# A change to a kernel

A Trainium2 kernel in raw Bass. Each change is traced through the code before it is run; then its result is given, and at the end why.

## The inputs

From the reference program:

~~~python
kernel_name = 'mk_xattn_ffn_d2_seqx_r4_1f1418'
~~~

The reference program's inputs, by name, type and shape:

~~~text
x: float32 [8, 256, 512]
ctx_2048: float32 [8, 256, 512]
mask_BxS2_ff1: float32 [8, 256]
L0_xattn_Wq: float32 [512, 512]
L0_xattn_bq: float32 [512]
L0_xattn_Wk: float32 [512, 512]
L0_xattn_bk: float32 [512]
L0_xattn_Wv: float32 [512, 512]
L0_xattn_bv: float32 [512]
L0_xattn_Wqf: float32 [64, 32]
L0_xattn_Wkf: float32 [64, 32]
L0_xattn_Wo: float32 [512, 512]
L0_xattn_bo: float32 [512]
L0_ffn_w_gate: float32 [1664, 512]
L0_ffn_w_up: float32 [1664, 512]
L0_ffn_w_down: float32 [512, 1664]
L1_xattn_wq: float32 [512, 2048]
L1_xattn_wk: float32 [512, 512]
L1_xattn_wv: float32 [512, 512]
L1_xattn_wo: float32 [2048, 512]
L1_xattn_wk_ctx: float32 [512, 512]
L1_xattn_wv_ctx: float32 [512, 512]
L1_xattn_q_norm_w: float32 [128]
L1_xattn_k_norm_w: float32 [128]
L1_ffn_gate_w: float32 [2048, 512]
L1_ffn_gate_b: float32 [2048]
L1_ffn_val_w: float32 [2048, 512]
L1_ffn_val_b: float32 [2048]
L1_ffn_out_w: float32 [512, 2048]
L1_ffn_out_b: float32 [512]
~~~

## The kernel

This version passes the check below. Parts that the changes do not touch are left out, as marked.

~~~python
from contextlib import ExitStack
import numpy as np
import concourse.bass as bass
from concourse import mybir
F32 = mybir.dt.float32
F32R = mybir.dt.float32r
BF16 = mybir.dt.bfloat16
ALU = mybir.AluOpType
ACT = mybir.ActivationFunctionType
AX = mybir.AxisListType
P = 128
B, S, D = 8, 256, 512
TB = S // P
NT = B * TB
KC = D // P
# ... lines 16 to 27 left out
def flat(t3):
    return t3[:, :, :].rearrange("p a b -> p (a b)")
def pair_matmul(pe, out, terms):
    n = 3 * len(terms)
    k = 0
    for (lh, ll), (rh, rl) in terms:
        for a, b in ((lh, rh), (lh, rl), (ll, rh)):
            mm = pe.matmul(out, a, b, start=(k == 0), stop=(k == n - 1))
            k += 1
    return mm
class Tensors:
# ... lines 39 to 46 left out
    def sem(self, name):
        self.semaphores.append(self.nc.alloc_semaphore(f"{self.phase}_{name}"))
        return self.semaphores[-1]
    def sems(self, prefix, names):
        return {n: self.sem(f"{prefix}_{n}") for n in names.split()}
# ... lines 52 to 56 left out
class TernaryWeights:
    def __init__(self, t, name, raw_dram, out_dram, w_scale, magic):
# ... lines 59 to 63 left out
        self.inv, self.magic = t.sb(name + "_inv", [P, 3]), magic
        self.loaded, self.abs_done, self.summed, self.full, self.scaled, self.rounded, self.capped, self.ternary, self.stored = (
            t.sem(f"{name}_{n}") for n in "loaded abs_done summed full scaled rounded capped ternary stored".split())
# ... lines 67 to 76 left out
    def add_up(self, dve, c, first):
# ... lines 78 to 80 left out
        else:
            dve.wait_ge(self.summed, c)
            dve.tensor_tensor(self.total[:, :], self.total[:, :], self.part[:, :], ALU.add).then_inc(self.summed, 1)
# ... lines 84 to 87 left out
    def scales(self, dve, ps):
        dve.wait_ge(self.full, 1)
        dve.tensor_scalar(self.w_scale[:, :], ps[:, 0:3], 1.0 / (P * self.chunks * self.width), Q_EPS, ALU.mult, ALU.max).then_inc(self.scaled, 1)
        dve.wait_ge(self.scaled, 1)
        dve.reciprocal(self.inv[:, :], self.w_scale[:, :]).then_inc(self.scaled, 1)
    def round(self, act, c, j, first):
# ... lines 94 to 97 left out
        act.activation(self.raw[:, j, :], self.raw[:, j, :], ACT.Identity, bias=self.magic[:, :], scale=self.inv[:, j:j + 1]).then_inc(self.rounded, 1)
# ... lines 99 to 106 left out
def linear_attention_phase(nc, d, stack, w_scales):
    t = Tensors(nc, stack, "a")
    wq, wk, wv, wo = (t.pair(n, [P, KC, D]) for n in ("wq", "wk", "wv", "wo"))
# ... lines 110 to 114 left out
    stage = t1.raw[:, :, :].rearrange("p a b -> p (a b)")[:, 0:NST * 2 * D].rearrange("p (i n) -> p i n", i=NST)
    ones = t.sb("ones", [P, P])
    bqk = t.sb("bqk", [P, 2, KC])
    bv = t.sb("bv", [P, D])
    bo = t.sb("bo", [P, D])
    ident = t.sb("ident", [P, P])
# ... lines 121 to 123 left out
    x_ln = t.sb("x_ln", [P, TB, D])
    x_res = t.sb("x_res", [P, TB, D])
# ... lines 126 to 130 left out
    rows = t.sb("rows", [P, TB, D])
# ... lines 132 to 141 left out
    area = [t.ps(f"ps{i}", [P, 1024]) for i in range(4)]
    full = t.sems("full", "xnT kT o0 o1 qT oT kf0 kf1 y v qfa qfb kv")
    hi = t.sems("hi", "xnT oT ctx")
    done = t.sems("done", "xnT kT o qT oT kf y v qfa qfb kv ctx")
    loaded = t.sems("loaded", "const feat x ctx res mask " + " ".join(f"stage{i}" for i in range(NST)))
    init_done, half_ready, feat_zero = t.sem("init_done"), t.sem("half_ready"), t.sem("feat_zero")
    split_hi, split_lo = t.sem("split_hi"), t.sem("split_lo")
    ln_stats, ln_mom, ln_var, ln_rstd, xn_ready = (t.sem(n) for n in ("ln_stats", "ln_mom", "ln_var", "ln_rstd", "xn_ready"))
    den_done, rden_done, res_ready, stored = (t.sem(n) for n in ("den_done", "rden_done", "res_ready", "stored"))
# ... lines 151 to 167 left out
    with nc.Block() as block:
        @block.sync
        def _(sp):
            sp.dma_start(x_ln[:, :, :], x_b[0]).then_inc(loaded["x"], 16)
            sp.dma_start(ctx_raw[:, :, :], d["ctxT"][0]).then_inc(loaded["ctx"], 16)
            for c in range(NCH):
                if c == 2:
                    for dst, src in ((ident[:, :], d["ident"]), (bqk[:, 0, :], d["bq"]), (bqk[:, 1, :], d["bk"]),
                                     (bv[:, :], row_bcast(d["bv"], D)), (bo[:, :], row_bcast(d["bo"], D))):
# ... lines 177 to 185 left out
                src = weights[c // 2][0][:, (c % 2) * 2 * D:(c % 2 + 1) * 2 * D]
                sp.dma_start(stage[:, c % NST, :], src).then_inc(loaded[f"stage{c % NST}"], 16)
            def weights_of(b, k):
                front = k < B
                if k == 0:
                    sp.wait_ge(split_lo, NCH)
                for tw in both:
# ... lines 193 to 195 left out
                    elif k > 0:
                        sp.wait_ge(tw.abs_done, 3 * b)
                    if front:
                        tw.load(sp, b if k < TWC else b - TWC)
            def turn(b, k):
                front, back, prep = parts(k)
                if prep:
# ... lines 203 to 207 left out
                if prep:
                    sp.wait_ge(done["kf"], 2 * (b + 1))
                    sp.dma_start(mask_b[:, :], d["mask"][b + 1]).then_inc(loaded["mask"], 16)
                if back:
                    sp.wait_ge(done["y"], b)
                    sp.dma_start(xw_b[b - 1], x_res[:, :, :]).then_inc(stored, 16)
                if front:
                    if back:
                        sp.wait_ge(stored, 16 * b)
                    sp.dma_start(x_res[:, :, :], x_b[b]).then_inc(loaded["res"], 16)
# ... lines 218 to 222 left out
        def _(pe):
            def transposes(ps, rows):
                for c in range(KC):
                    for tt in range(TB):
                        mm = pe.transpose(ps[:, c * S + tt * P:c * S + tt * P + P], rows[:, tt, c * P:c * P + P], ident[:, :])
                return mm
            def project_T(ps, w, xT):
                for c in range(KC):
                    mm = pair_matmul(pe, ps[:, c * S:c * S + S],
                                     [([w[z][:, k, c * P:c * P + P] for z in range(2)], [xT[z][:, k, :] for z in range(2)])
                                      for k in range(KC)])
                return mm
            def project_rows(ps, xT, w):
                for tt in range(TB):
                    mm = pair_matmul(pe, ps[:, tt * D:tt * D + D],
                                     [([xT[z][:, k, tt * P:tt * P + P] for z in range(2)], [w[z][:, k, :] for z in range(2)])
                                      for k in range(KC)])
                return mm
# ... lines 241 to 243 left out
            def k_features(tt, ps):
                for c in range(KC):
                    mm = pe.matmul(ps[:, c * 256:c * 256 + 256], kT[:, c, tt * P:tt * P + P], feat[:, 1, :], start=True, stop=True)
                return mm
            def q_features(ps, first_pair):
                for j in range(4):
                    pr = first_pair + j
                    mm = pe.matmul(ps[:, j * S:j * S + S], feat[:, 0, (pr % 2) * P:(pr % 2) * P + P], qT[:, pr // 2, :], start=True, stop=True)
                return mm
            def key_values():
                for pr in range(PAIRS):
                    for tt in range(TB):
                        mm = pe.matmul(per_pair(area[2], pr), kf[:, tt, pr * P:pr * P + P], v[:, tt, 2 * pr:2 * pr + 2, :],
                                       start=(tt == 0), stop=(tt == TB - 1))
                return mm
            def outputs(tt):
                for pr in range(PAIRS):
                    mm = pe.matmul(per_pair(area[2 + tt], pr), qf[:, pr, tt * P:tt * P + P], kv[:, pr, :], start=True, stop=True)
                return mm
            def turn(b, k):
                front, back, _ = parts(k)
                if front:
# ... lines 266 to 284 left out
                if front:
# ... lines 286 to 292 left out
                if front:
# ... lines 294 to 303 left out
                if front:
# ... lines 305 to 322 left out
        def _(act):
            def ctx_hi(b, first):
# ... lines 325 to 327 left out
                act.copy(ctxT[0][:, :, :], ctx_raw[:, :, :]).then_inc(hi["ctx"], 1)
            ctx_hi(0, True)
            def weight_hi(c):
                w = weights[c // 2][1][0]
                act.wait_ge(loaded[f"stage{c % NST}"], 16 * (c // NST + 1))
                act.copy(w[:, 2 * (c % 2):2 * (c % 2) + 2, :], stage[:, c % NST, :].rearrange("p (k n) -> p k n", k=2)).then_inc(split_hi, 1)
# ... lines 334 to 341 left out
            def turn(b, k):
                front, back, prep = parts(k)
                if back:
# ... lines 345 to 347 left out
                    for h in range(2):
                        src = per_bank(area[2])[64 * h:64 * h + 64].rearrange("p k (r c) -> p k r c", r=4)
                        for bank in range(2):
                            ins = act.copy(kv[64 * h:64 * h + 64, 4 * bank:4 * bank + 4, HW * h:HW * h + HW],
                                           src[:, bank, :, HW * h:HW * h + HW])
                    ins.then_inc(done["kv"], 1)
                if front:
# ... lines 355 to 357 left out
                    act.copy(flat(xnT[0]), area[0][:, :]).then_inc(hi["xnT"], 1)
# ... lines 359 to 364 left out
                    for c in range(KC):
                        ins = act.activation(kT[:, c, :], area[1][:, c * S:c * S + S], ACT.Identity, bias=bqk[:, 1, c:c + 1])
# ... lines 367 to 378 left out
                    for c in range(KC):
                        ins = act.activation(qT[:, c, :], area[0][:, c * S:c * S + S], ACT.Identity, bias=bqk[:, 0, c:c + 1])
                    ins.then_inc(done["qT"], 1)
                if back:
# ... lines 383 to 385 left out
                    act.copy(flat(oT[0]), area[2][:, :]).then_inc(hi["oT"], 1)
                if front and back:
                    weights_pass(t0, b, k, (2,))
                    weights_pass(t1, b, k, range(3))
                if prep:
                    ctx_hi(b + 1, False)
                if front:
# ... lines 393 to 402 left out
        def _(pool):
# ... lines 404 to 409 left out
            def rstd_of(b):
                pool.wait_ge(ln_mom, b + 1)
                pool.tensor_tensor(var[:, :], moments[:, :, 1], eps[:, :], ALU.add).then_inc(ln_var, 1)
# ... lines 413 to 417 left out
            def res_bias(b):
                pool.wait_ge(loaded["res"], 16 * (b + 1))
                for tt in range(TB):
                    ins = pool.tensor_tensor(x_res[:, tt, :], x_res[:, tt, :], bo[:, :], ALU.add)
                ins.then_inc(res_ready, 1)
# ... lines 423 to 426 left out
            def turn(b, k):
                front, _, prep = parts(k)
                if prep:
                    rstd_of(b + 1)
                    ctx_lo(b + 1)
                if front:
# ... lines 433 to 435 left out
        def _(dve):
# ... lines 437 to 447 left out
            def normalise(b, first, after_rows):
# ... lines 449 to 453 left out
                for tt in range(TB):
                    ins = dve.tensor_scalar(xn[:, tt, :], x_ln[:, tt, :], moments[:, tt, 0:1], rstd[:, tt:tt + 1],
                                            ALU.subtract, ALU.mult)
# ... lines 457 to 467 left out
            def lo_part(step, dst, ps, n):
                dve.wait_ge(hi[step], n)
                dve.tensor_tensor(dst[1], ps, f32(dst[0]), ALU.subtract).then_inc(done[step], 1)
            def turn(b, k):
                front, back, prep = parts(k)
# ... lines 473 to 476 left out
                if front:
# ... lines 478 to 481 left out
                if back:
                    for tt in range(TB):
                        heads = per_bank(area[2 + tt]).rearrange("p k (h c) -> p k h c", c=HW)
                        dve.wait_ge(full[f"o{tt}"], b)
                        if tt == 0 and front:
                            dve.wait_ge(full["xnT"], b + 1)
                        if tt == 0 and not front:
                            dve.wait_ge(full["oT"], b - 1)
                        dve.tensor_scalar(den[:, tt, :].rearrange("p (k h) -> p k h", k=2), heads[:, :, :, HD0], 1e-8, None, ALU.add).then_inc(den_done, 1)
# ... lines 491 to 493 left out
                        dve.tensor_tensor(o_rows[:, tt, :].rearrange("p (k h e) -> p k h e", k=2, e=HD0), heads[:, :, :, 0:HD0],
                                          rden[:, tt, :].rearrange("p (k h) -> p k h", k=2).unsqueeze(3).broadcast_to([P, 2, 8, HD0]),
                                          ALU.mult).then_inc(done["o"], 1)
                if prep:
# ... lines 498 to 505 left out
                if front:
# ... lines 507 to 509 left out
                    for tt, a in ((0, 3), (1, 1)):
                        dve.wait_ge(full[f"kf{tt}"], b + 1)
                        dve.tensor_scalar(kf[:, tt, :], area[a][:, :], 0.0, mask_b[:, tt:tt + 1], ALU.max, ALU.mult).then_inc(done["kf"], 1)
                if prep:
# ... lines 514 to 517 left out
                if back:
                    dve.wait_ge(full["y"], b)
                    dve.wait_ge(res_ready, b)
                    dve.tensor_tensor(x_res[:, :, :], area[2][:, :].rearrange("p (t n) -> p t n", t=TB), x_res[:, :, :],
                                      ALU.add).then_inc(done["y"], 1)
                if front:
                    dve.wait_ge(full["v"], b + 1)
                    for tt in range(TB):
                        ins = dve.tensor_tensor(v[:, tt, :, 0:HD0], area[0][:, tt * D:tt * D + D].rearrange("p (h e) -> p h e", e=HD0),
                                                bv[:, :].rearrange("p (h e) -> p h e", e=HD0), ALU.add)
# ... lines 528 to 537 left out
def ffn_phase(nc, d, stack, phase, width, biased, ternary, src, dst, w_scale):
    t = Tensors(nc, stack, phase)
    HC = width // P
# ... lines 541 to 543 left out
    w_down = t.sb("w_down", [P, HC, D], BF16)
    ident = t.sb("ident", [P, P])
    ident_b = t.sb("ident_b", [P, P], BF16)
    consts = t.sb("consts", [P, 3])
    half, eps, magic = (consts[:, i:i + 1] for i in range(3))
    carrier = t.sb("carrier", [P, 1])
    if biased:
        gate_b, up_b, down_b = t.sb("gate_b", [P, width]), t.sb("up_b", [P, width]), t.sb("down_b", [P, D])
    x_ln, x_res, xn, xq_f = (t.sb(n, [P, D]) for n in ("x_ln", "x_res", "xn", "xq_f"))
    xq = t.sb("xq", [P, D], BF16)
    xqT = t.sb("xqT", [P, KC, P], BF16)
    stats, moments, var, rstd = t.sb("stats", [P, 6]), t.sb("moments", [P, 2]), t.sb("var", [P, 1]), t.sb("rstd", [P, 1])
    x_max, x_step, x_inv = (t.sb(n, [P, 1]) for n in ("x_max", "x_step", "x_inv"))
    x_dq = t.sb("x_dq", [P, 2])
    gate, h = t.sb("gate", [P, width]), t.sb("h", [P, width])
    up = t.sb("up", [P, width]) if biased else None
    h_max, h_top, h_step, h_inv, h_dq = t.sb("h_max", [P, 2]), *(t.sb(n, [P, 1]) for n in ("h_top", "h_step", "h_inv", "h_dq"))
    hq = t.sb("hq", [P, width], BF16)
    hqT = t.sb("hqT", [P, HC, P], BF16)
    y = t.sb("y", [P, D])
    if not biased:
        y_stats, y_moments, y_var, y_rstd = t.sb("y_stats", [P, 6]), t.sb("y_moments", [P, 2]), t.sb("y_var", [P, 1]), t.sb("y_rstd", [P, 1])
        yn = t.sb("yn", [P, D])
        ynT = t.sb("ynT", [P, KC, P])
    area = [t.ps(f"ps{i}", [P, 1024]) for i in range(4)]
    full = t.sems("full", "xqT ynT gate up hqT_lo hqT y")
    done = t.sems("done", "xqT ynT gate up hqT_lo hqT_hi y")
    loaded = t.sems("loaded", "const bias x res gate up down")
# ... lines 572 to 581 stand in the diff
        with eng.Fori(3, NT - 2) as n:
            tile(n, 3)
        for n in range(NT - 2, NT + (1 if biased else 2)):
            tile(n, n)
    def parts(k):
        return k < NT, 1 <= k <= NT, not biased and k >= 2, k + 1 < NT, k + 2 < NT
    with nc.Block() as block:
        @block.sync
        def _(sp):
            sp.dma_start(x_ln[:, :], x_t[0]).then_inc(loaded["x"], 16)
            sp.dma_start(ident[:, :], d["ident"]).then_inc(loaded["const"], 16)
            for j, (name, w) in enumerate((("gate", w_gate), ("up", w_up), ("down", w_down))):
                sp.dma_start(flat(w).rearrange("p (c n) -> p c n", c=TWC),
                             ternary[:, :, j, :].rearrange("c p n -> p c n")).then_inc(loaded[name], 16)
                if j == 1:
                    sp.wait_ge(ln["xn"], 1)
                    sp.dma_start(x_ln[:, :], x_t[1]).then_inc(loaded["x"], 16)
            if biased:
                for dst, src, n in ((gate_b, "gate_b", width), (up_b, "up_b", width), (down_b, "down_b", D)):
                    sp.dma_start(dst[:, :], row_bcast(d[src], n)).then_inc(loaded["bias"], 16)
            def tile(n, k):
                front, mid, late, _, prep = parts(k)
                if prep:
                    sp.wait_ge(ln["xn"], n + 2)
                    sp.dma_start(x_ln[:, :], x_t[n + 2]).then_inc(loaded["x"], 16)
                if late:
                    sp.wait_ge(done["ynT"], n - 1)
                    sp.dma_start(d["xnT"][n - 2], ynT[:, :, :]).then_inc(storedT, 16)
                if mid:
                    sp.wait_ge(done["y"], n)
                    sp.dma_start(out_t[n - 1], y[:, :]).then_inc(stored, 16)
                if front:
                    sp.dma_start(x_res[:, :], x_t[n]).then_inc(loaded["res"], 16)
            run(sp, tile)
            sp.wait_ge(stored, 16 * NT)
            if not biased:
                sp.wait_ge(storedT, 16 * NT)
        @block.tensor
        def _(pe):
            pe.wait_ge(ident_ready, 1)
            def x_T(n):
                pe.wait_ge(ln["xq"], n + 1)
                for c in range(KC):
                    mm = pe.transpose(area[2][:, :].bitcast(BF16)[:, c * P:c * P + P], xq[:, c * P:c * P + P], ident_b[:, :])
                mm.then_inc(full["xqT"], 1)
            x_T(0)
            def tile(n, k):
                front, mid, late, next_x, _ = parts(k)
                if front:
                    pe.wait_ge(done["xqT"], n + 1)
                    if k > 1:
                        pe.wait_ge(done["hqT_hi"], n - 1)
                    for half_no in range(2):
                        for w, a, name in ((w_gate, 0, "gate"), (w_up, 1, "up")):
                            if a == 1 and half_no == 0 and k > 0:
# ... lines 637 to 643 stand in the diff
                            for q in range(2):
                                col = half_no * H2 + q * Q4
                                for c in range(KC):
                                    mm = pe.matmul(area[2 * half_no + a][:, q * 512:q * 512 + Q4], xqT[:, c, :],
                                                   w[:, c, col:col + Q4], start=(c == 0), stop=(c == KC - 1))
                            mm.then_inc(full[name], 1)
                if mid:
                    pe.wait_ge(hs["hq"], 2 * n)
                    if front:
                        pe.wait_ge(done["gate"], 2 * n + 1)
                    for c in range(HC):
                        mm = pe.transpose(area[0][:, :].bitcast(BF16)[:, c * P:c * P + P], hq[:, c * P:c * P + P], ident_b[:, :])
                        if c == 7:
                            mm.then_inc(full["hqT_lo"], 1)
                    mm.then_inc(full["hqT"], 1)
                if next_x:
                    pe.wait_ge(done["gate"], 2 * n + 2)
# ... lines 661 to 672 stand in the diff
                        pe.wait_ge(loaded["down"], 16)
                    pe.wait_ge(done["hqT_lo"], n)
                    if front:
                        pe.wait_ge(done["up"], 2 * n + 1)
                    else:
                        pe.wait_ge(done["y"], n - 1)
                    for c in range(HC):
                        if c == 8:
                            pe.wait_ge(done["hqT_hi"], n)
                        mm = pe.matmul(area[1][:, 0:D], hqT[:, c, :], w_down[:, c, :], start=(c == 0), stop=(c == HC - 1))
                    mm.then_inc(full["y"], 1)
            run(pe, tile)
        def halves(ps):
            return ps[:, :].rearrange("p (k c) -> p k c", k=2)[:, :, 0:Q4]
        def hid(tensor, half_no):
            return tensor[:, half_no * H2:half_no * H2 + H2].rearrange("p (k c) -> p k c", k=2)
        @block.scalar
        def _(act):
            act.wait_ge(loaded["const"], 16)
            act.copy(ident_b[:, :], ident[:, :]).then_inc(ident_ready, 1)
            act.wait_ge(init_done, 1)
            def quantise_x(n, k):
                act.wait_ge(ln["inv"], n + 1)
                if k > 0:
                    act.wait_ge(ln["xq"], n)
                act.activation(xq_f[:, :], xn[:, :], ACT.Identity, bias=magic, scale=x_inv[:, :]).then_inc(ln["xq_f"], 1)
            def evict_xT(n):
                act.wait_ge(full["xqT"], n + 1)
                act.copy(flat(xqT), area[2][:, :].bitcast(BF16)[:, 0:D]).then_inc(done["xqT"], 1)
# ... lines 702 to 704 left out
            def tile(n, k):
                front, mid, late, next_x, prep = parts(k)
                if front:
                    if k > 0:
                        act.wait_ge(hs["prod"] if biased else done["up"], 2 * n)
                    for half_no in range(2):
                        if biased:
                            act.wait_ge(done["gate"], 2 * n + half_no + 1)
                            act.activation(hid(gate, half_no), hid(gate, half_no), ACT.Silu).then_inc(hs["silu"], 1)
                        else:
                            act.wait_ge(full["gate"], 2 * n + half_no + 1)
                            act.wait_ge(ln["dq"], n + 1)
                            act.activation(hid(gate, half_no), halves(area[2 * half_no]), ACT.Silu, scale=x_dq[:, 0:1]).then_inc(done["gate"], 1)
                if mid:
                    act.wait_ge(full["hqT_lo"], n)
                    if k > 1:
                        act.wait_ge(full["y"], n - 1)
                    act.copy(hqT[:, 0:8, :].rearrange("p a b -> p (a b)"), area[0][:, :].bitcast(BF16)[:, 0:1024]).then_inc(done["hqT_lo"], 1)
                    act.wait_ge(full["hqT"], n)
                    act.copy(hqT[:, 8:HC, :].rearrange("p a b -> p (a b)"),
                             area[0][:, :].bitcast(BF16)[:, 1024:HC * P]).then_inc(done["hqT_hi"], 1)
                if next_x:
                    evict_xT(n + 1)
                if late:
# ... lines 729 to 735 stand in the diff
                        act.activation(hid(h, half_no), hid(h, half_no), ACT.Identity, bias=magic, scale=h_inv[:, :]).then_inc(hs["hq_f"], 1)
                if prep:
                    quantise_x(n + 2, 2)
            run(act, tile)
        @block.gpsimd
        def _(pool):
            pool.memset(half, -0.5)
            pool.memset(eps, LN_EPS)
            pool.memset(magic, MAGIC).then_inc(init_done, 1)
            def rstd_of(chain, mom, v, r, n):
                pool.wait_ge(chain["mom"], n)
                pool.tensor_tensor(v[:, :], mom[:, 1:2], eps, ALU.add).then_inc(chain["var"], 1)
                pool.wait_ge(chain["var"], n)
                pool.tensor_tensor(r[:, :], v[:, :], half, ALU.pow).then_inc(chain["rstd"], 1)
            def round_x(n, k):
                pool.wait_ge(ln["xq_f"], n + 1)
                if k > 0:
                    pool.wait_ge(full["xqT"], n)
                pool.tensor_tensor(xq[:, :], xq_f[:, :], magic.broadcast_to([P, D]), ALU.subtract).then_inc(ln["xq"], 1)
            pool.wait_ge(init_done, 1)
            rstd_of(ln, moments, var, rstd, 1)
            round_x(0, 0)
            rstd_of(ln, moments, var, rstd, 2)
            round_x(1, 1)
            def tile(n, k):
                front, mid, late, _, prep = parts(k)
                if front and biased:
                    for half_no in range(2):
                        pool.wait_ge(hs["silu"], 2 * n + half_no + 1)
                        pool.wait_ge(done["up"], 2 * n + half_no + 1)
                        if half_no == 0 and k > 0:
                            pool.wait_ge(hs["hq"], 2 * n)
                        pool.tensor_tensor(hid(h, half_no), hid(gate, half_no), hid(up, half_no), ALU.mult).then_inc(hs["prod"], 1)
                if prep:
                    rstd_of(ln, moments, var, rstd, n + 3)
                if front:
                    for half_no in range(2):
                        pool.wait_ge(hs["hq_f"], 2 * n + half_no + 1)
                        if half_no == 0 and k > 0:
                            pool.wait_ge(full["hqT"], n)
                        pool.tensor_tensor(hid(hq, half_no), hid(h, half_no), magic.unsqueeze(2).broadcast_to([P, 2, Q4]),
                                           ALU.subtract).then_inc(hs["hq"], 1)
                if prep:
# ... lines 779 to 784 stand in the diff
            def moments_of(chain, st, mom, src, n):
                dve.bn_stats(st[:, :], src[:, :]).then_inc(chain["stats"], 1)
                dve.wait_ge(chain["stats"], n)
                dve.memset(carrier[:, :], 0.0)
                dve.bn_aggr(mom[:, :], st[:, :]).then_inc(chain["mom"], 1)
            def normalise(chain, dst, src, mom, r, n):
                dve.wait_ge(chain["rstd"], n)
                dve.tensor_scalar(dst[:, :], src[:, :], mom[:, 0:1], r[:, :], ALU.subtract, ALU.mult)\
                   .then_inc(chain["xn" if chain is ln else "yn"], 1)
            def x_moments(n):
                dve.wait_ge(loaded["x"], 16 * (n + 1))
                moments_of(ln, stats, moments, x_ln, n + 1)
            def x_scale(n, k):
                if k > 0:
                    dve.wait_ge(ln["xq_f"], n)
                normalise(ln, xn, x_ln, moments, rstd, n + 1)
                dve.wait_ge(ln["xn"], n + 1)
                dve.tensor_reduce(x_max[:, :], xn[:, :], AX.X, ALU.max, apply_absolute_value=True).then_inc(ln["max"], 1)
                dve.wait_ge(ln["max"], n + 1)
                if k > 0:
                    dve.wait_ge(ln["dq"], n)
                dve.tensor_scalar(x_step[:, :], x_max[:, :], Q_EPS, 1.0 / 127.0, ALU.max, ALU.mult).then_inc(ln["step"], 1)
                dve.wait_ge(ln["step"], n + 1)
                dve.reciprocal(x_inv[:, :], x_step[:, :]).then_inc(ln["inv"], 1)
            def dequant_x(n):
                dve.tensor_tensor(x_dq[:, :], x_step[:, :].broadcast_to([P, 2]), w_scale[:, 0:2], ALU.mult).then_inc(ln["dq"], 1)
            x_moments(0)
            x_scale(0, 0)
            dequant_x(0)
            x_moments(1)
            x_scale(1, 1)
            def gate_up_biased(n, half_no, k):
                if half_no == 0:
                    if k == 0:
                        dve.wait_ge(loaded["bias"], 16 * 3)
                    dve.wait_ge(ln["dq"], n + 1)
                    if k > 0:
                        dve.wait_ge(hs["prod"], 2 * n)
                dve.wait_ge(full["gate"], 2 * n + half_no + 1)
                dve.scalar_tensor_tensor(out=hid(gate, half_no), in0=halves(area[2 * half_no]), scalar=x_dq[:, 0:1],
                                         in1=hid(gate_b, half_no), op0=ALU.mult, op1=ALU.add).then_inc(done["gate"], 1)
                dve.wait_ge(full["up"], 2 * n + half_no + 1)
                dve.scalar_tensor_tensor(out=hid(up, half_no), in0=halves(area[2 * half_no + 1]), scalar=x_dq[:, 1:2],
                                         in1=hid(up_b, half_no), op0=ALU.mult, op1=ALU.add).then_inc(done["up"], 1)
            def gated(n, half_no, k):
                dve.wait_ge(full["up"], 2 * n + half_no + 1)
                dve.wait_ge(done["gate"], 2 * n + half_no + 1)
                if half_no == 0 and k > 0:
                    dve.wait_ge(hs["hq"], 2 * n)
                dve.scalar_tensor_tensor(out=hid(h, half_no), in0=halves(area[2 * half_no + 1]), scalar=x_dq[:, 1:2],
                                         in1=hid(gate, half_no), op0=ALU.mult, op1=ALU.mult).then_inc(done["up"], 1)
            def h_max_of(n, half_no):
                dve.wait_ge(hs["prod"] if biased else done["up"], 2 * n + half_no + 1)
                dve.tensor_reduce(h_max[:, half_no:half_no + 1], h[:, half_no * H2:half_no * H2 + H2], AX.X, ALU.max,
                                  apply_absolute_value=True).then_inc(hs["max"], 1)
            def tile(n, k):
                front, mid, late, next_x, prep = parts(k)
                if front:
                    (gate_up_biased if biased else gated)(n, 0, k)
                    if not biased:
                        h_max_of(n, 0)
                if late:
                    if k > 2:
                        dve.wait_ge(full["ynT"], n - 2)
                    normalise(lny, yn, y, y_moments, y_rstd, n - 1)
                if front:
# ... lines 851 to 856 stand in the diff
                    dve.wait_ge(hs["top"], n + 1)
                    if k > 0:
                        dve.wait_ge(hs["dq"], n)
                    dve.tensor_scalar(h_step[:, :], h_top[:, :], Q_EPS, 1.0 / 127.0, ALU.max, ALU.mult).then_inc(hs["step"], 1)
                    dve.wait_ge(hs["step"], n + 1)
                    if k > 0:
                        dve.wait_ge(hs["hq_f"], 2 * n)
                    dve.reciprocal(h_inv[:, :], h_step[:, :]).then_inc(hs["inv"], 1)
# ... lines 865 to 891 stand in the diff
    t = Tensors(nc, stack, "c")
    KB = 2 * TB
    LAST = G1 * B - 1
    def keys_of(tt):
        return TB + tt + 1
    wq, wkv, wkv_ctx = t.pair("wq", [P, KC, HG * HD1]), t.pair("wkv", [P, KC, 2 * HD1]), t.pair("wkv_ctx", [P, KC, 2 * HD1])
    wo = t.pair("wo", [P, HG, D])
    raw_wq, raw_wkv, raw_wo = t.sb("raw_wq", [P, KC, HG * HD1]), t.sb("raw_wkv", [P, 2, KC, 2 * HD1]), t.sb("raw_wo", [P, HG, D])
    raw_xn, raw_ctx = t.sb("raw_xn", [P, KC, TB, P]), t.sb("raw_ctx", [P, KC, S])
    xnT, ctxT = t.pair("xnT", [P, KC, S]), t.pair("ctxT", [P, KC, S])
    q_w, k_w = t.sb("q_w", [P, 2, HD1]), t.sb("k_w", [P, 2, HD1])
    cos, sin = t.sb("cos", [P, TB, HD1]), t.sb("sin", [P, TB, HD1])
    q_cos, q_sin, k_cos, k_sin = (t.sb(n, [P, TB, HD1]) for n in ("q_cos", "q_sin", "k_cos", "k_sin"))
    consts = t.sb("consts", [P, 2 + 2 * HG])
    half, q_eps, k_eps = consts[:, 0:HG], consts[:, HG:2 * HG], consts[:, 2 * HG:2 * HG + 2]
    ident, causal = t.sb("ident", [P, P]), t.sb("causal", [P, P])
    ident_r, causal_r = t.sb("ident_r", [P, P], F32R), t.sb("causal_r", [P, P], F32R)
    q_raw = t.sb("q_raw", [P, TB, HG * HD1])
    sq = t.sb("sq", [P, TB, HG * HD1])
    sq_k = t.sb("sq_k", [P, TB, HD1])
    q_ss, q_sse, q_scale = (t.sb(n, [P, TB, HG]) for n in ("q_ss", "q_sse", "q_scale"))
    k_ss, k_sse, k_rms = (t.sb(n, [P, 2, TB]) for n in ("k_ss", "k_sse", "k_rms"))
    q_a, q_b = t.sb("q_a", [P, HG, HD1]), t.sb("q_b", [P, HG, HD1])
    k_a, k_b = t.sb("k_a", [P, TB, HD1]), t.sb("k_b", [P, TB, HD1])
    q_rows = t.sb("q_rows", [P, TB, HG * HD1])
# ... lines 917 to 924 left out
    x_res = t.sb("x_res", [P, TB, D])
    y = t.sb("y", [P, TB, D])
# ... lines 927 to 936 left out
    full = t.sems("full", "q qT0 qT1 kv kv_ctx keysT s pT o wo")
    hi = t.sems("hi", "qT keysT v pT oT xn ctx w")
    done = t.sems("done", "q_raw q qT kv kv_ctx keysT s pT o wo xn ctx")
    w_lo = t.sem("w_lo")
    loaded = t.sems("loaded", "const xn ctx res wq wkv wo")
    init_done, tables, rope_w = t.sem("init_done"), t.sem("tables"), t.sem("rope_w")
    lk = t.sems("lk", "ssq sseq scq qb sqk ssk ssek rk ka krot max bias psum pinv p ysum")
    stored = t.sem("stored")
# ... lines 945 to 966 left out
    with nc.Block() as block:
        @block.sync
        def _(sp):
# ... lines 970 to 974 left out
            for name, dst_c in (("ident", ident), ("causal", causal), ("cos", cos), ("sin", sin)):
# ... lines 976 to 985 left out
            def turn(g, b, n, pos):
# ... lines 987 to 1003 left out
                res = src_b if isinstance(g, int) and g == 0 else dst_b
                sp.dma_start(x_res[:, :, :], res[b]).then_inc(loaded["res"], 16)
# ... lines 1006 to 1013 left out
        def _(pe):
# ... lines 1015 to 1020 left out
            def keys_values(ps, xT, w, name):
                for tt in range(TB):
                    mm = pair_matmul(pe, ps[:, tt * 2 * HD1:(tt + 1) * 2 * HD1],
                                     [([xT[z][:, k, tt * P:tt * P + P] for z in range(2)], [w[z][:, k, :] for z in range(2)])
                                      for k in range(KC)])
                mm.then_inc(full[name], 1)
            def queries_T(tt, n):
                for h in range(HG):
                    mm = pe.transpose(qT_ps[tt][:, h * P:h * P + P], q_rows[:, tt, h * P:h * P + P], ident[:, :])
                mm.then_inc(full[f"qT{tt}"], 1)
            def scores(u, n):
                tt, pr = divmod(u, 2)
                kb = keys_of(tt)
                for j in range(2):
                    h = 2 * pr + j
                    out = s_area[u][:, j * 512:j * 512 + kb * P]
                    for k, (x, z) in enumerate(((0, 0), (0, 1), (1, 0))):
                        if k == 2:
                            pe.matmul(out[:, (kb - 1) * P:kb * P], ident_r[:, :], causal_r[:, :], start=False, stop=False)
                        mm = pe.matmul(out, qT[x][:, h, tt * P:tt * P + P], keysT[z][:, 0:kb, :].rearrange("p k c -> p (k c)"),
                                       start=(k == 0), stop=(k == 2))
                mm.then_inc(full["s"], 1)
            def probs_T(u, n):
                pe.wait_ge(lk["p"], 4 * n + u + 1)
                for k in range(keys_of(u // 2)):
                    for j in range(2):
                        o = (2 * k + j) * P
                        mm = pe.transpose(t_area[u][:, o:o + P], probs[:, u, j, k * P:k * P + P], ident[:, :])
                mm.then_inc(full["pT"], 1)
# ... lines 1050 to 1061 left out
            def turn(g, b, n, pos):
# ... lines 1063 to 1076 left out
                for k in range(KB):
                    mm = pe.transpose(keysT_ps[:, k * P:k * P + P], k_rows[:, k, :], ident[:, :])
                mm.then_inc(full["keysT"], 1)
# ... lines 1080 to 1111 left out
        def _(act):
            act.wait_ge(loaded["const"], 16 * 10)
            act.copy(ident_r[:, :], ident[:, :]).then_inc(tables, 1)
            act.copy(causal_r[:, :], causal[:, :]).then_inc(tables, 1)
            def weights_hi(which, k):
                act.wait_ge(loaded[which], 16 * k * (2 if which == "wkv" else 1))
                if which == "wq":
                    act.copy(flat(wq[0]), flat(raw_wq)).then_inc(hi["w"], 1)
                elif which == "wkv":
                    act.copy(flat(wkv[0]), raw_wkv[:, 0, :, :].rearrange("p a b -> p (a b)")).then_inc(hi["w"], 1)
                    act.copy(flat(wkv_ctx[0]), raw_wkv[:, 1, :, :].rearrange("p a b -> p (a b)")).then_inc(hi["w"], 1)
                else:
                    act.copy(flat(wo[0]), flat(raw_wo)).then_inc(hi["w"], 1)
            def xn_hi(k):
                act.wait_ge(loaded["xn"], 32 * k)
                act.copy(flat(xnT[0]), raw_xn[:, :, :, :].rearrange("p a b c -> p (a b c)")).then_inc(hi["xn"], 1)
            def ctx_hi(k):
                act.wait_ge(loaded["ctx"], 16 * k)
                act.copy(flat(ctxT[0]), flat(raw_ctx)).then_inc(hi["ctx"], 1)
            def copy_q(k, tt):
# ... lines 1132 to 1134 left out
                act.copy(q_raw[:, tt, :], q_ps[tt]).then_inc(done["q_raw"], 1)
# ... lines 1136 to 1152 left out
            def kv_part(name, i, n, first):
# ... lines 1154 to 1159 left out
                act.copy(v[0][:, o:o + TB, :], kvp[:, :, HD1:2 * HD1]).then_inc(hi["v"], 1)
            def exps(u, n, first):
                kb = keys_of(u // 2)
                act.wait_ge(lk["bias"], 4 * n + u + 1)
                if not first:
                    act.wait_ge(full["pT"], 4 * (n - 1) + u + 1)
                for j in range(2):
                    h = 2 * (u % 2) + j
                    ins = act.activation(probs[:, u, j, 0:kb * P], s_area[u][:, j * 512:j * 512 + kb * P], ACT.Exp,
                                         bias=n_bias[:, u, j:j + 1], scale=q_scale[:, u // 2, h:h + 1],
                                         accum_out=p_sum[:, u, j:j + 1])
                ins.then_inc(done["s"], 1)
            def probsT_hi(u, n):
# ... lines 1173 to 1175 left out
                act.copy(probsT[u // 2][0][:, 0:kb, 2 * pr:2 * pr + 2, :],
                         t_area[u][:, 0:kb * 2 * P].rearrange("p (k j q) -> p k j q", j=2, q=P)).then_inc(hi["pT"], 1)
            def oT_hi(tt, n):
                act.wait_ge(full["o"], 2 * n + tt + 1)
                act.copy(oT[0][:, :, tt * P:tt * P + P], o_ps[tt].rearrange("p (h q) -> p h q", h=HG)).then_inc(hi["oT"], 1)
            def turn(g, b, n, pos):
                first, last = pos == "first", pos == "last"
                for tt in range(TB):
                    act.wait_ge(full[f"qT{tt}"], n + 1)
                    act.copy(qT[0][:, :, tt * P:tt * P + P], qT_ps[tt].rearrange("p (h q) -> p h q", h=HG)).then_inc(hi["qT"], 1)
# ... lines 1186 to 1194 left out
                act.copy(flat(keysT[0]), keysT_ps).then_inc(hi["keysT"], 1)
# ... lines 1196 to 1214 left out
        def _(pool):
# ... lines 1216 to 1219 left out
            for i, (out, table, w) in enumerate(((q_cos, cos, q_w[:, 0, :]), (q_sin, sin, q_w[:, 1, :]),
                                                 (k_cos, cos, k_w[:, 0, :]), (k_sin, sin, k_w[:, 1, :]))):
                for tt in range(TB):
                    ins = pool.tensor_tensor(out[:, tt, :], table[:, tt, :], w, ALU.mult)
# ... lines 1224 to 1227 left out
            def ctx_lo(k):
                pool.wait_ge(hi["ctx"], k)
                pool.tensor_tensor(flat(ctxT[1]), flat(raw_ctx), f32(flat(ctxT[0])), ALU.subtract).then_inc(done["ctx"], 1)
            def q_rotate(n, tt):
# ... lines 1232 to 1238 left out
                pool.tensor_tensor(q_a[:, :, :], rows, cos_w, ALU.mult)
                pool.tensor_tensor(q_b[:, :, 0:64], rows[:, :, 64:128], sin_w[:, :, 0:64], ALU.mult)
                pool.tensor_tensor(q_b[:, :, 64:128], rows[:, :, 0:64], sin_w[:, :, 64:128], ALU.mult).then_inc(lk["qb"], 1)
# ... lines 1242 to 1244 left out
                pool.tensor_tensor(q_rows[:, tt, :], q_a[:, :, :].rearrange("p a b -> p (a b)"), q_b[:, :, :].rearrange("p a b -> p (a b)"),
                                   ALU.add).then_inc(done["q"], 1)
            def q_mean(k, tt):
                pool.wait_ge(lk["ssq"], k)
                pool.tensor_tensor(q_sse[:, tt, :], q_ss[:, tt, :], q_eps, ALU.add).then_inc(lk["sseq"], 1)
# ... lines 1250 to 1252 left out
            def k_norm(i, n):
                pool.wait_ge(lk["ssk"], 2 * n + i + 1)
                pool.tensor_tensor(k_sse[:, i, :], k_ss[:, i, :], k_eps, ALU.add).then_inc(lk["ssek"], 1)
# ... lines 1256 to 1283 left out
        def _(dve):
            def weight_lo(which, k):
                dve.wait_ge(hi["w"], k)
                pair_t, raw = {"wq": (wq, flat(raw_wq)), "wkv": (wkv, raw_wkv[:, 0, :, :].rearrange("p a b -> p (a b)")),
                               "wkv_ctx": (wkv_ctx, raw_wkv[:, 1, :, :].rearrange("p a b -> p (a b)")), "wo": (wo, flat(raw_wo))}[which]
                dve.tensor_tensor(flat(pair_t[1]), raw, f32(flat(pair_t[0])), ALU.subtract).then_inc(w_lo, 1)
# ... lines 1290 to 1292 left out
            def rotate(a_out, b_out, rows, cos_w, sin_w):
                dve.tensor_tensor(a_out, rows, cos_w, ALU.mult)
                dve.tensor_tensor(b_out[:, :, 0:64], rows[:, :, 64:128], sin_w[:, :, 0:64], ALU.mult)
                return dve.tensor_tensor(b_out[:, :, 64:128], rows[:, :, 0:64], sin_w[:, :, 64:128], ALU.mult)
# ... lines 1297 to 1305 left out
            def kv_part(i, name, n, first, last):
# ... lines 1307 to 1309 left out
                dve.tensor_reduce(k_ss[:, i, :], sq_k[:, :, :], AX.X, ALU.add).then_inc(lk["ssk"], 1)
# ... lines 1311 to 1314 left out
                if name == "kv":
                    rotate(k_a[:, :, :], k_b[:, :, :], kvp[:, :, 0:HD1], k_cos[:, :, :], k_sin[:, :, :]).then_inc(lk["ka"], 1)
                    dve.wait_ge(lk["ka"], n + 1)
                    dve.tensor_tensor(k_a[:, :, :], k_a[:, :, :], k_b[:, :, :], ALU.add).then_inc(lk["krot"], 1)
                    dve.wait_ge(lk["krot"], n + 1)
                    dve.wait_ge(lk["rk"], 2 * n + 1)
                    for tt in range(TB):
                        ins = dve.tensor_scalar(k_rows[:, o + tt, :], k_a[:, tt, :], k_rms[:, 0, tt:tt + 1], None, ALU.mult)
                else:
# ... lines 1324 to 1326 left out
                    for tt in range(TB):
                        ins = dve.scalar_tensor_tensor(out=k_rows[:, o + tt, :], in0=kvp[:, tt, 0:HD1], scalar=k_rms[:, 1, tt:tt + 1],
                                                       in1=k_w[:, 0, :], op0=ALU.mult, op1=ALU.mult)
                ins.then_inc(done[name], 1)
            def row_max(u, n):
# ... lines 1332 to 1338 left out
                dve.scalar_tensor_tensor(out=n_bias[:, u, :], in0=s_max[:, u, :], scalar=-1.0, in1=q_scale[:, u // 2, 2 * pr:2 * pr + 2],
                                         op0=ALU.mult, op1=ALU.mult).then_inc(lk["bias"], 1)
            def normalise(u, n):
# ... lines 1342 to 1344 left out
                for j in range(2):
                    row = probs[:, u, j, 0:keys_of(u // 2) * P]
                    ins = dve.tensor_scalar(row, row, p_inv[:, u, j:j + 1], None, ALU.mult)
# ... lines 1348 to 1355 left out
            def residual(tt, n, first):
                dve.wait_ge(full["wo"], 2 * n + tt + 1)
                if tt == 0:
                    dve.wait_ge(loaded["res"], 16 * (n + 1))
                    if not first:
                        dve.wait_ge(stored, 16 * n)
                dve.tensor_tensor(y[:, tt, :], wo_ps[tt], x_res[:, tt, :], ALU.add).then_inc(done["wo"], 1)
            def turn(g, b, n, pos):
# ... lines 1364 to 1376 left out
                lo_of([flat(keysT[z]) for z in range(2)], keysT_ps, hi["keysT"], n + 1, done["keysT"])
# ... lines 1378 to 1413 left out
def kernel(**inputs):
# ... lines 1415 to 1419 left out
    L["x"] = a["x"].reshape(B * S, D)
# ... lines 1421 to 1431 left out
    L["gate_b"], L["up_b"], L["down_b"] = a["L1_ffn_gate_b"], a["L1_ffn_val_b"], a["L1_ffn_out_b"]
# ... lines 1433 to 1437 left out
    L["wo"] = np.stack([tiled(w, HG) for w in a["L1_xattn_wo"].reshape(G1, HG * HD1, D)])
    L["qw"], L["kw"] = a["L1_xattn_q_norm_w"], a["L1_xattn_k_norm_w"]
    L["ident"] = np.eye(P, dtype=f)
    L["causal"] = np.where(np.arange(P)[None, :] > np.arange(P)[:, None], NEG, 0.0).astype(f)
    inv = (1.0 / 10000.0 ** (np.arange(0, HD1, 2, dtype=f) / f(HD1))).astype(f)
    freqs = np.outer(np.arange(S, dtype=f), inv).astype(f)
# ... lines 1444 to 1452 left out
    d["out"] = nc.dram_tensor("out_0", (B * S, D), F32, kind="ExternalOutput").ap()
    for name in ("ffn0", "ffn1"):
        d[f"{name}_ternary"] = nc.dram_tensor(f"{name}_ternary", L[f"{name}_w"].shape, BF16, kind="Internal").ap()
    d["xw"] = nc.dram_tensor("xw", (B * S, D), F32, kind="Internal").ap()
    d["xnT"] = nc.dram_tensor("xnT", (NT, P, KC, P), F32, kind="Internal").ap()
    build(nc, d)
    r = run(nc, [arrays], core_ids=[0])
    return r.results[0]["out_0"].reshape(B, S, D)
~~~

## The check

Each version is built for the chip and then run in the instruction-level simulator with its race detector on. The run must end, and the outputs must be finite and agree with the reference within bounds. A version can fail by a data race, a semaphore race, a deadlock, NaN or inf, wrong values, a read of memory that it has not written, or a refusal by the build. The simulator fills memory that was never written with NaN and refuses most reads of bytes that still belong to an earlier tile. The race detector takes semaphore waits and drains, with what follows from them, as order. Queue order serves between TensorE's matmuls and transposes, except in the row-tile case below; on another engine it does not order a compute instruction's write after an earlier compute instruction's read, whatever the distance. It also counts as data races, when nothing orders them, two engines on one PSUM bank and 32-partition quadrant, reads included; two matmuls from different row tiles of one tiling mode into one bank and quadrant; and two Pool instructions in which different Q7 cores both read or both write the same 16 partitions, the cores being counted from each operand's start partition. A wait on an engine's compute instruction covers its earlier compute instructions. Most reads of SBUF or PSUM bytes last written under another tensor's name are refused, padding included.

## Change 1, to the kernel above

~~~diff
--- before.py
+++ after.py
@@ -572,10 +572,12 @@
     init_done, ident_ready = t.sem("init_done"), t.sem("ident_ready")
     ln = t.sems("ln", "stats mom var rstd xn max step inv dq xq_f xq")
     lny = t.sems("lny", "stats mom var rstd yn") if not biased else None
-    hs = t.sems("h", "prod max top step inv dq hq_f hq silu y_part")
+    hs = t.sems("h", "prod max top step inv dq hq_f hq silu")
+    res_ready = t.sem("res_ready")
     stored, storedT = t.sem("stored"), t.sem("storedT")
     x_t = src.rearrange("(t p) n -> t p n", p=P)
     out_t = dst.rearrange("(t p) n -> t p n", p=P)
+    y_T = area[2][:, D:2 * D]
     def run(eng, tile):
         for n in range(3):
             tile(n, n)
@@ -637,7 +639,7 @@
                                 pe.wait_ge(done["up"], 2 * n)
                                 if k > 1:
                                     pe.wait_ge(done["y"], n - 1)
-                            if a == 1 and half_no == 1 and late and k > 2:
+                            if a == 0 and half_no == 1 and late and k > 2:
                                 pe.wait_ge(done["ynT"], n - 2)
                             if half_no == 0 and k == 0:
                                 pe.wait_ge(loaded[name], 16)
@@ -661,12 +663,12 @@
                     x_T(n + 1)
                 if late:
                     pe.wait_ge(lny["yn"], n - 1)
-                    if front:
-                        pe.wait_ge(done["up"], 2 * n + 2)
-                    else:
+                    if not next_x and front:
+                        pe.wait_ge(done["gate"], 2 * n + 2)
+                    elif not front:
                         pe.wait_ge(done["ynT"], n - 2)
                     for c in range(KC):
-                        mm = pe.transpose(area[3][:, c * P:c * P + P], yn[:, c * P:c * P + P], ident[:, :])
+                        mm = pe.transpose(y_T[:, c * P:c * P + P], yn[:, c * P:c * P + P], ident[:, :])
                     mm.then_inc(full["ynT"], 1)
                 if mid:
                     if k == 1:
@@ -729,7 +731,7 @@
                     if k > 2:
                         act.wait_ge(storedT, 16 * (n - 2))
                     act.wait_ge(full["ynT"], n - 1)
-                    act.copy(flat(ynT), area[3][:, 0:D]).then_inc(done["ynT"], 1)
+                    act.copy(flat(ynT), y_T).then_inc(done["ynT"], 1)
                 if front:
                     act.wait_ge(hs["inv"], n + 1)
                     for half_no in range(2):
@@ -779,6 +781,11 @@
                     round_x(n + 2, 2)
                 if mid and not biased:
                     rstd_of(lny, y_moments, y_var, y_rstd, n)
+                if front and biased:
+                    pool.wait_ge(loaded["res"], 16 * (n + 1))
+                    if k == 0:
+                        pool.wait_ge(loaded["bias"], 16 * 3)
+                    pool.tensor_tensor(x_res[:, :], x_res[:, :], down_b[:, :], ALU.add).then_inc(res_ready, 1)
             run(pool, tile)
         @block.vector
         def _(dve):
@@ -851,6 +858,9 @@
                     (gate_up_biased if biased else gated)(n, 1, k)
                     if biased:
                         h_max_of(n, 0)
+                if prep:
+                    x_moments(n + 2)
+                if front:
                     h_max_of(n, 1)
                     dve.wait_ge(hs["max"], 2 * n + 2)
                     dve.tensor_tensor(h_top[:, :], h_max[:, 0:1], h_max[:, 1:2], ALU.max).then_inc(hs["top"], 1)
@@ -865,27 +875,27 @@
                 if next_x:
                     dequant_x(n + 1)
                 if prep:
-                    x_moments(n + 2)
+                    x_scale(n + 2, 2)
                 if mid:
                     dve.wait_ge(full["y"], n)
-                    dve.wait_ge(loaded["res"], 16 * n)
+                    if biased:
+                        dve.wait_ge(res_ready, n)
+                    else:
+                        dve.wait_ge(loaded["res"], 16 * n)
                     dve.wait_ge(hs["dq"], n)
                     if k > 1:
                         dve.wait_ge(stored, 16 * (n - 1))
                         if late:
                             dve.wait_ge(lny["yn"], n - 1)
                     dve.scalar_tensor_tensor(out=y[:, :], in0=area[1][:, 0:D], scalar=h_dq[:, :], in1=x_res[:, :],
-                                             op0=ALU.mult, op1=ALU.add).then_inc(hs["y_part"] if biased else done["y"], 1)
-                    if biased:
-                        dve.wait_ge(hs["y_part"], n)
-                        dve.tensor_tensor(y[:, :], y[:, :], down_b[:, :], ALU.add).then_inc(done["y"], 1)
-                    else:
+                                             op0=ALU.mult, op1=ALU.add).then_inc(done["y"], 1)
+                    if not biased:
                         dve.wait_ge(done["y"], n)
                         moments_of(lny, y_stats, y_moments, y, n)
                 if front:
+                    if mid and biased:
+                        dve.wait_ge(done["y"], n)
                     dve.tensor_tensor(h_dq[:, :], h_step[:, :], w_scale[:, 2:3], ALU.mult).then_inc(hs["dq"], 1)
-                if prep:
-                    x_scale(n + 2, 2)
             run(dve, tile)
     end_phase(nc, t)
 def softmax_attention_phase(nc, d, stack, src, dst):
~~~

### Trace

1. The diff, in order.
 - Semaphores: `y_part` goes, `res_ready` comes, so the count is unchanged. `y_T = area[2][:, D:2 * D]` names columns 512..1023 of `area[2]`.
 - PE front: the `done["ynT"] >= n - 2` wait moves from `up` half 1 (`area[3]`) to `gate` half 1 (`area[2]`).
 - PE late: the waits change and the transposes write `y_T`.
 - ACT late: the copy reads `y_T`.
 - Pool, biased: `x_res += down_b`, which increments `res_ready`.
 - DVE: `x_moments(n + 2)` moves before `h_max_of(n, 1)`.
 - DVE: `x_scale(n + 2, 2)` moves before the y step. The biased y step becomes one instruction that waits on `res_ready`. A `done["y"]` wait is added before the `h_dq` write.

2. Geometry of `y_T`. Each area is [P, 1024] fp32, 4096 bytes, two 2 KiB banks; four areas fill the eight. `y_T` is the second bank of `area[2]`. `x_T` writes 512 bf16 elements, 1024 bytes, all in the first bank. The `gate` half 1 matmuls use both banks (q=0 at column 0, q=1 at 512). So `y_T` shares a bank only with `gate` half 1, q=1. The Trainium skill's PSUM page makes two engines in one bank and quadrant a collision; here the ACT copy of xqT (first bank) and the PE transposes (second bank) are apart.

3. Can the `y_T` transposes of tile n hit ACT's Silu read of `area[2]`?
 - When `next_x` holds, PE has already run `pe.wait_ge(done["gate"], 2 * n + 2)` before `x_T(n + 1)`.
 - At n = NT-1 (15), `not next_x and front` gives the same wait, value 32.
 - At n = 16 and 17 no new gate is written, and 32 was waited at n = 15.
 Unbiased `done["gate"]` comes from the Silu itself, so both halves have been read.

4. Can `gate` half 1 of tile n overwrite `y_T` before ACT copies it? In tile m the transposes bring `full["ynT"]` to m-1, and the copy brings `done["ynT"]` to m-1. Tile n must see tile n-1's copy, value n-2. The new condition `a == 0 and half_no == 1 and late and k > 2` waits for exactly that. n=2: no earlier transposes. n=3: waits 1, from tile 2. n=15: waits 13. This wait also covers the later transposes of the same tile. Non-front n=16 waits 14 and n=17 waits 15, each the preceding tile's copy.

5. Removed: `done["up"] >= 2n + 2` in late. It guarded `area[3]`, which now holds only `up` half 1. Its next writer, tile n+1, follows `pe.wait_ge(done["up"], 2 * n)` at n+1, the same value 2n+2. The y matmul into `area[1]` still has `done["up"] >= 2n + 1`. Nothing else used the removed wait.

6. Deadlock on PE/ACT? PE tile n needs ACT's tile n-1 copy, which needs PE's tile n-1 transposes, already issued, and `storedT >= 16 * (n - 3)`, from SP tile n-2. No edge points forward. The late transposes need `lny["yn"] >= n - 1`, which DVE issues early in tile n after Pool's tile n-1 `rstd_of(lny, ...)`.

7. Early `x_moments(n + 2)`: does its data arrive? It needs `loaded["x"] >= 16(n + 3)`. SP tile n issues that DMA first, after `ln["xn"] >= n + 2`, from `x_scale(n + 1)` in DVE tile n-1 (or the prologue at n=0). SP tile n-1 before it needs `done["y"] >= n - 1` and `done["ynT"] >= n - 2`, both from tile n-1. Nothing waits on DVE tile n.
 Write after read: `moments` is overwritten after DVE has waited `ln["xn"] >= n + 2` and `ln["rstd"] >= n + 2`, covering DVE's normalise and Pool's read. `stats` was read by the earlier `bn_aggr`, whose `mom` increment led to that `rstd`.

8. Early `x_scale(n + 2, 2)`.
 - It waits `ln["xq_f"] >= n + 2`: ACT's `quantise_x(n + 1)` at the end of tile n-1. At n=0 this lies in ACT's prologue, whose calls are left out; that wait existed before at the same value.
 - It waits `ln["rstd"] >= n + 3`: Pool's `rstd_of` in tile n, after the products. These need `silu` and `done["up"]`, both from earlier DVE/ACT work.
 - It waits `ln["dq"] >= n + 2`: `dequant_x(n + 1)` is issued directly above it, so `x_step` is read before being overwritten.
 None of these needs y of tile n, so moving y later forms no cycle. Pool's `rstd_of(lny, ...)` still comes after `round_x(n + 2)`, which now gets its input sooner.

9. Pool's `x_res` add. Operands are fp32 SBUF [P, 512], legal on Pool, the same partitions on each core. The load is covered by `loaded["res"] >= 16(n + 1)`; `down_b` by `loaded["bias"] >= 48`, all three DMAs. At k > 0 the earlier wait on the same queue still holds.
 Is the next `x_res` DMA ordered after the add? SP waits `done["y"] >= n`; DVE's y of that count waited `res_ready >= n`, which follows the add of tile n-1. That chain orders write, read and reload.

10. Does the add hang Pool? At tile n it needs SP's DMA, which needs `done["y"] >= n` from DVE tile n. That y needs `res_ready >= n`, from Pool tile n-1. At n=0 SP has no `mid` wait. Pool tile n reaches its add only after `round_x(n + 2)`, fed by DVE's `x_scale`, which precedes y. At n = NT the y step waits 16, and Pool tile 15 gives the sixteenth. The chain unrolls.

11. Same-engine hazards around y. The biased y reads `h_dq`, and the following `h_dq` write is separated by `dve.wait_ge(done["y"], n)`. Unbiased has that wait before `moments_of`. At n=0 there is no y. `y` itself is rewritten only after `stored >= 16(n - 1)`. PE's reuse of `area[1]` waits `done["y"] >= n - 1` in tile n, the count of the preceding tile's y. With one instruction, `done["y"]` now marks the full result.

12. Values: the bias is added to the residual before the scaled product, once per tile, because each x_res is freshly loaded. Only rounding changes.

13. Weighing: no fault was found in the printed lines. The riskiest new access is PE's transpose into the bank shared with `gate` half 1, q=1; it is closed by `done["gate"] >= 2n + 2` before it and the moved `done["ynT"] >= n - 2` after it. The forecast is that the version will pass.

Verdict before the run: it passes the check (chance of passing: 90 in 100).

### Result

The version passed the check.

## Why change 1 passed

A near version failed with a data race:

~~~text
RaceCondition: Single-core race (core 0)
WRITE(d_h_dq) without proper synchronization with prior op READ(d_h_dq) which is DVE instruction #2040, but this WRITE is only synchronized with DVE instructions through #2038.
Prior Instruction I-9383 : DVE TensorScalarPtr wait:S[d_h_dq]>=1 out=[dt.float32@d_y_set:[[512, 128], [1, 512]]] in=[dt.float32@d_ps1_set:[[1024, 128], [1, 512]], dt.float32@d_h_dq_set:[[1, 128], [1, 1]], dt.float32@d_x_res_set:[[512, 128], [1, 512]]] op0=AluOpType.mult reverse0=False op1=AluOpType.add reverse1=False apply_transpose=False is_tensor_scalar_addr=False is_scalar_tensor_tensor=True is_tensor_tensor_scan=False negate_second_output=False  update:S[d_done_y]++1
[cut]
~~~

From that version to this one:

~~~diff
--- before.py
+++ after.py
@@ -664,10 +664,8 @@
                 if late:
                     pe.wait_ge(lny["yn"], n - 1)
-                    if k == NT:
-                        pe.wait_ge(done["gate"], 2 * n)
-                    if not front:
+                    if not next_x and front:
+                        pe.wait_ge(done["gate"], 2 * n + 2)
+                    elif not front:
                         pe.wait_ge(done["ynT"], n - 2)
-                    if k == NT - 1:
-                        pe.wait_ge(done["gate"], 2 * n + 2)
                     for c in range(KC):
                         mm = pe.transpose(y_T[:, c * P:c * P + P], yn[:, c * P:c * P + P], ident[:, :])
@@ -896,4 +894,6 @@
                         moments_of(lny, y_stats, y_moments, y, n)
                 if front:
+                    if mid and biased:
+                        dve.wait_ge(done["y"], n)
                     dve.tensor_tensor(h_dq[:, :], h_step[:, :], w_scale[:, 2:3], ALU.mult).then_inc(hs["dq"], 1)
             run(dve, tile)
~~~

The easiest place to break was the biased phase's `h_dq`. Before the change, the y product read `h_dq` and `dve.wait_ge(hs["y_part"], n)` followed it, so that wait also ordered the read before the next write of `h_dq`. The change deletes `y_part`. Only the added lines `if mid and biased:` / `dve.wait_ge(done["y"], n)` now stand between the read and `dve.tensor_tensor(h_dq[:, :], ...)`.

The near version lacks those lines. Its message names the WRITE of `d_h_dq` and the prior READ, DVE instruction #2040, whose `wait:S[d_h_dq]>=1` and `update:S[d_done_y]++1` mark it as the y product of tile 1. The write was synchronized only through #2038.

The deciding rule is the check's: on an engine other than TensorE, queue order does not order a write after an earlier read. The Trainium skill's Vector engine page measures a same-engine read-after-write hazard and gives no measurement of a write after a read, so what the chip would do here is not known from it. The unbiased path has its own `dve.wait_ge(done["y"], n)` before `moments_of`.

The other difference, in the `done["gate"]` waits, asks for the same 32 at tile 15. The message does not touch it.

The trace in hindsight. The forecast was right. Step 11 decided it: it names the `h_dq` read, the following write, and the `dve.wait_ge(done["y"], n)` between them, which is what the near version's run shows to be needed. Recounted: `done["gate"]` 32 at n=15; `done["ynT"]` 1 at n=3, 13 at n=15, 14 at n=16; `loaded["x"]` 16(n + 3); `res_ready` 16 at n=16. Step 13 ranked the `y_T` bank as riskiest; the near version failed instead at `h_dq`, which step 11 had closed. Step 8 rested partly on ACT's left-out prologue at n=0. The pass settles, for the simulator, the doubts about deadlock in steps 6 to 10.

To carry over. When a change merges two VectorE instructions and drops the semaphore wait between them, list every later write that this wait also ordered after an earlier read, and check that a remaining or new wait covers it.
